# A change to a kernel

A Trainium2 kernel in raw Bass. Each change is traced through the code before it is run; then its result is given, and at the end why.

## The inputs

From the reference program:

~~~python
kernel_name = 'mk_adj_resnorm_d2_adj_r2_2f5a1f'
_drawn_inputs = setup_inputs
def setup_inputs(seed: int=0):
    np.random.seed(seed)
    _w = jnp.asarray
    def _rec_inputs():
        import jax
        import jax.numpy as jnp
        _gk = jax.random.key(seed)
        x = -9.806e-05 + 1 * jax.random.normal(jax.random.fold_in(_gk, 1), (4096, 64), jnp.float32)
        _a = jax.random.bernoulli(jax.random.fold_in(_gk, 2), 0.000488281, (4096, 4096))
        _a = jnp.logical_or(_a, jnp.swapaxes(_a, -1, -2))
        _a = jnp.logical_or(_a, jnp.eye(4096, dtype=bool))
        adj = _a.astype(jnp.int32)
        return (x, adj)
    x, adj = _rec_inputs()
    def _L0_gnn_setup():
        import jax, jax.numpy as jnp
        import numpy as np
        N = 4096
        D = 64
        NEG_INF = -9000000000000000.0
        LEAKY_SLOPE = 0.01
        key = jax.random.key(seed)
        k1, k2, k3 = jax.random.split(key, 3)
        h = jax.random.normal(k1, (N, D), dtype=jnp.float32)
        adj = jax.random.randint(k2, (N, N), 0, 2, dtype=jnp.int32)
        bound = float(np.sqrt(6.0 / (2 * D + 1)))
        a = jax.random.uniform(k3, (2 * D, 1), dtype=jnp.float32, minval=-bound, maxval=bound)
        return {'h': h, 'adj': adj, 'a': a}
    _L0_gnn_all = _L0_gnn_setup()
    _L0_gnn_in = {k: v for k, v in _L0_gnn_all.items() if k in ('a',)}
    del _L0_gnn_all
    def _L1_gnn_setup():
        import jax, jax.numpy as jnp
        import numpy as np
        ALPHA = 0.2
        NEG_INF = -9000000000000000.0
        key = jax.random.key(seed)
        k1, k2, k3, k4 = jax.random.split(key, 4)
        N, F_IN, F_OUT = (512, 64, 64)
        h = jax.random.normal(k1, (N, F_IN), dtype=jnp.float32)
        adj = jax.random.randint(k2, (N, N), 0, 2, dtype=jnp.int32)
        lim_W = 1.414 * np.sqrt(6.0 / (F_IN + F_OUT))
        W = jax.random.uniform(k3, (F_IN, F_OUT), minval=-lim_W, maxval=lim_W, dtype=jnp.float32)
        lim_a = 1.414 * np.sqrt(6.0 / (2 * F_OUT + 1))
        a = jax.random.uniform(k4, (2 * F_OUT, 1), minval=-lim_a, maxval=lim_a, dtype=jnp.float32)
        return {'h': h, 'adj': adj, 'W': W, 'a': a}
    _L1_gnn_all = _L1_gnn_setup()
    _L1_gnn_in = {k: v for k, v in _L1_gnn_all.items() if k in ('W', 'a')}
    del _L1_gnn_all
    return {'x': x, 'adj': adj, 'L0_gnn_a': _L0_gnn_in['a'], 'L1_gnn_W': _L1_gnn_in['W'], 'L1_gnn_a': _L1_gnn_in['a']}
def setup_inputs(seed=0):
    import zlib
    import numpy as np
    out = dict(_drawn_inputs(seed))
    spreads = {}
    factors = {}
    for name, (base, spread) in spreads.items():
        noise = np.random.default_rng([zlib.crc32(name.encode()), seed]).standard_normal(out[name].shape)
        drawn = base * np.exp(spread * noise) if base else spread * noise
        out[name] = jnp.asarray(drawn.astype(out[name].dtype))
    for name, factor in factors.items():
        out[name] = (out[name] * factor).astype(out[name].dtype)
    return out
~~~

## The kernel

This version passes the check below. Parts that the changes do not touch are left out, as marked.

~~~python
from contextlib import ExitStack
import concourse.bass as bass
from concourse import mybir
P = 128
N = 4096
F = 64
NQ = 8
TI = 4
KB = 8
NB = 4
ROWS = TI * P
KP = 2
NU = KB // KP
UW = KP * P
FD = F + 1
PD = F + 2
SPLIT = 3
WC = SPLIT * FD
SR = 8
MR = 4
SLOPE = (0.01, 0.2)
# ... lines 22 to 31 left out
LEAD = 2
LOOKS = (3, 5, 6)
LATE_LOOKS = (2, 4, 5, 6, 3)
# ... lines 35 to 41 stand in the diff
AX = mybir.AxisListType
F32 = mybir.dt.float32
BF16 = mybir.dt.bfloat16
# ... lines 45 to 51 left out
def fast_attention(nc, x, adj, a0, w1, a1, x1_dram, out, flag, stored):
    with ExitStack() as ctx:
        def sb(name, shape, dt):
            return ctx.enter_context(nc.sbuf_tensor(name, shape, dt))
        def ps(name, shape, dt):
            return ctx.enter_context(nc.psum_tensor(name, shape, dt))
        def sem(name):
            return ctx.enter_context(nc.semaphore(name))
        mask_t = sb("mask_t", [P, NQ, NU, TI * P], U32)
# ... lines 61 to 67 left out
        val = sb("val", [P, KB * NB, FD], F32)
        split = sb("split", [P, 2, NB, 2, 2, FD], F32)
        x_chunks = sb("x_chunks", [P, NQ * TI, F], F32)
# ... lines 71 to 74 left out
        ident = sb("ident", [P, P], F32)
        ones = sb("ones", [P, 1], F32)
        share = sb("share", [P, 1], F32)
        att1 = sb("att1", [F, 2], F32)
        proj = sb("proj", [P, 2, PD], F32)
# ... lines 80 to 85 stand in the diff
        acol = sb("acol", [P, 2, 2, NQ, TI], F32)
        stat = sb("stat", [P, 2], F32)
        gst = sb("gst", [2, 4], F32)
# ... lines 89 to 93 left out
        lone = sb("lone", [P, TI], F32)
        small = sb("small", [P, 6, TI], F32)
        bst = sb("bst", [P, TI, 6], F32)
# ... lines 97 to 103 stand in the diff
        wt = xout[0:F, :, :].rearrange("p t d -> p (t d)")[:, 0:P]
        acc = [ps(f"acc{t}", [P, 512], F32) for t in range(TI)]
        tb = ps("tb", [P, TI, P], F32)
        pg = ps("pg", [P, 512], F32)
        srcb = ps("srcb", [P, 2, 512], F32)
# ... lines 109 to 114 stand in the diff
        ones_set = sem("ones_set")
        ident_zero = sem("ident_zero")
        ident_set = sem("ident_set")
        ones_col = sem("ones_col")
        proj_zero = sem("proj_zero")
        wt_turned = sem("wt_turned")
        wt_copied = sem("wt_copied")
# ... lines 122 to 128 stand in the diff
        d_set = sem("d_set")
        looked = sem("looked")
        packed = sem("packed")
# ... lines 132 to 144 left out
        dcen_set = sem("dcen_set")
        b_set = sem("b_set")
# ... lines 147 to 179 left out
        out_end = sem("out_end")
        adj_v = adj.rearrange("(q p t) (u j) -> q u p t j", t=TI, p=P, u=NU)
# ... lines 182 to 188 stand in the diff
            return wmov[:, layer].rearrange("p (g b) c -> p g b c", b=NB)[:, i]
        def top_of(i):
            return parts_of(i).rearrange("p b s r c -> p (b s r c)").bitcast(BF16)\
                .rearrange("p (b s r c h) -> p b s r c h", b=NB, s=2, r=2, h=2)[:, :, :, :, :, 1]
# ... lines 193 to 195 left out
        mask_pairs = mask_t[:, :, :, :].rearrange("p q u i -> p (q u) i")
# ... lines 197 to 215 left out
        def is_first(q):
            return isinstance(q, int) and q == 0
        def is_second(q):
            return isinstance(q, int) and q == 1
# ... lines 220 to 240 left out
        def pair_ahead(layer, q, k):
            if layer == 1 or k % KP or is_last(q) and k == KB - KP or is_first(q) and k < KB - KP:
                return None
            return next_pair(q, k // KP)
        def mask_at(block):
# ... lines 246 to 257 stand in the diff
            return layer, q - 1, NQ * layer + q - 1
        def multiply(eng, ops, layer, i):
            n = NQ * layer + i
            g = i
            cs = slice(NB * g, NB * g + NB)
# ... lines 263 to 266 left out
            eng.wait_ge(b_set, b_lots(layer, g))
# ... lines 268 to 270 left out
            ops.tensor_tensor(parts_of(i)[:, :, :, 0, :], val[:, cs, :].unsqueeze(2).broadcast_to([P, NB, 2, FD]),
                              bcol[:, :, cs].rearrange("p s b -> p b s").unsqueeze(3).broadcast_to([P, NB, 2, FD]),
                              ALU.mult).then_inc(w_prod, 1)
        def epilogue_sums(eng, ops, layer, q, Q):
# ... lines 275 to 287 left out
            ops.tensor_tensor(num, num, tmp, ALU.add).then_inc(done, 1)
        def epilogue_empty_rows(eng, ops, layer, q, Q):
# ... lines 290 to 295 left out
            ops.tensor_tensor(den, num[:, :, F], zero_row, ALU.add).then_inc(done, 1)
            eng.wait_ge(mean_set, layer + 1)
            ops.tensor_tensor(tmpf, wide(zero_row, F), meanv[:, :].unsqueeze(1)
                                    .broadcast_to([P, TI, F]), ALU.mult).then_inc(done, 1)
            eng.wait_ge(done, base + 6)
            ops.tensor_tensor(numf, numf, tmpf, ALU.add).then_inc(done, 1)
        def epilogue_divide(eng, ops, layer, q, Q):
# ... lines 303 to 306 left out
            ops.tensor_tensor(numf, numf, wide(rden, F), ALU.mult).then_inc(done, 1)
            eng.wait_ge(done, base + 8)
            if layer == 1:
# ... lines 310 to 316 left out
                ops.tensor_scalar(tmpf, tmpf, -1.0, None, ALU.add).then_inc(done, 1)
                eng.wait_ge(done, base + 11)
                ops.tensor_tensor(numf, numf, tmpf, ALU.add).then_inc(done, 1)
                eng.wait_ge(done, base + 12)
            if layer == 0:
                ops.tensor_tensor(numf, numf, val[:, TI * q:TI * q + TI, 0:F], ALU.add).then_inc(done, 1)
            else:
                eng.wait_ge(res_landed, 16 * (q + 1))
                ops.tensor_tensor(numf, numf, resid[:, :, :], ALU.add).then_inc(done, 1)
        def epilogue_norm(eng, ops, layer, q, Q):
# ... lines 327 to 330 left out
            ops.tensor_scalar(var, mv[:, :, 1], EPS, None, ALU.add).then_inc(done, 1)
# ... lines 332 to 335 left out
        def epilogue_end(eng, ops, layer, q, Q):
# ... lines 337 to 345 left out
            ops.tensor_tensor(xout[:, :, :], numf, wide(rstd, F), ALU.mult).then_inc(done, 1)
        block = ctx.enter_context(nc.Block())
        @block.sync
# ... lines 349 to 354 stand in the diff
                sp.dma_start(att1[:, 1 - i:2 - i], a1[i * F:(i + 1) * F, :]).then_inc(w_landed, 16)
            def store(layer, q):
                sp.wait_ge(pdone[layer], EPI[layer] * (q + 1))
                sp.dma_start((x1_v if layer == 0 else out_v)[q], xout[:, :, :].rearrange("p t d -> p (t d)"))\
                    .then_inc(stored, 16)
            def load_resid(q):
                if later(q):
                    sp.wait_ge(pdone[1], EPI[1] * q - 4)
                sp.wait_ge(stored, 16 * NQ)
                sp.dma_start(resid[:, :, :].rearrange("p t d -> p (t d)"), x1_v[q]).then_inc(res_landed, 16)
# ... lines 365 to 369 left out
            all_supertiles(sp, body)
            sp.wait_ge(out_end, 1)
            sp.dma_start(out_v[NQ - 1], xout[:, :, :].rearrange("p t d -> p (t d)")).then_inc(stored, 16)
        @block.gpsimd
        def _(pool):
# ... lines 375 to 388 stand in the diff
                elif later(q):
                    pool.wait_ge(packed, pairs(q - 1, u))
# ... lines 391 to 418 stand in the diff
                done = before(layer, q)
                stages = {0: epilogue_sums, 1: epilogue_empty_rows, 2: epilogue_divide, 4: epilogue_norm,
                          5: epilogue_end}
                loads = {0: (0,), 3: (1,), 5: (2,), 6: (3,)} if layer == 0 and not (is_first(q) or is_last(q)) else {}
                groups = {}
                if layer == 0 and not (is_first(q) or is_second(q) or is_third(q)):
# ... lines 425 to 448 left out
            def add_values(g):
                pool.wait_ge(grp_set, 3 * g + 1)
                v = val[:, NB * g:NB * g + NB, 0:F]
                if g == 0:
                    nc.gpsimd.tensor_tensor(vsum[:, :, :], v[:, 0:2], v[:, 2:4], ALU.add).then_inc(val_summed, 1)
# ... lines 454 to 467 left out
            nc.gpsimd.tensor_tensor(lone_mean, wide(lone[:, :], F), meanv[:, :].unsqueeze(1).broadcast_to([P, TI, F]),
                                    ALU.mult).then_inc(lone_mean_set, 1)
            pool.wait_ge(var_end, 1)
            nc.gpsimd.tensor_tensor(rstd, var, mhalf, ALU.pow).then_inc(rstd_end, 1)
        @block.scalar
        def _(act):
# ... lines 474 to 499 stand in the diff
                if odd:
                    even_out(b, b_lots(1, g) - 1, g)
            def exps_of_s(layer, q0, q1):
                act.wait_ge(scen_set, s_lots(layer, q0))
                for side, scale in ((0, 1 - SLOPE[layer]), (1, SLOPE[layer] - 1)):
                    nc.scalar.activation(acol[:, layer, side, q0:q1, :].rearrange("p q t -> p (q t)"),
                                         scen[:, side, TI * q0:TI * q1], ACT.Exp, scale=scale).then_inc(a_set, 1)
            def keep_parts(layer, i):
                n = NQ * layer + i
                w = weights_of(layer, i).rearrange("p b (s c) -> p b s c", s=2)[:, :, :, 0:2 * FD]
                act.wait_ge(w_vec, WEIGH * n + 1)
                nc.scalar.copy(w, top_of(i).rearrange("p b s r c -> p b s (r c)")).then_inc(w_act, 1)
            def copy_turned(g):
# ... lines 513 to 516 left out
                nc.scalar.copy(xt[:, :, :], pg[:, 0:TI * F].rearrange("p (h i) -> p h i", i=P)).then_inc(xt_set, 1)
            def group_values(g):
# ... lines 519 to 521 left out
                vv = val[:, :, :].rearrange("p (g b) c -> p g b c", b=NB)
                dd = dcol[:, 1, :].rearrange("p (g b) -> p g b", b=NB)
                nc.scalar.copy(vv[:, g, :, 0:F], v[:, :, 0:F]).then_inc(grp_set, 1)
                nc.scalar.copy(dd[:, g, :], v[:, :, F]).then_inc(grp_set, 1)
                nc.scalar.copy(scol[:, 1, g, :], v[:, :, F + 1]).then_inc(grp_set, 1)
            def elu(q):
                act.wait_ge(pdone[1], EPI[1] * q + 9)
                nc.scalar.activation(tmp[:, :, 0:F], tmp[:, :, 0:F], ACT.Exp).then_inc(elu_exp, 1)
            def compare(layer, q, k):
                Q = NQ * layer + q
                u = KB * Q + k
# ... lines 533 to 539 stand in the diff
                for b in range(NB):
                    c = NB * k + b
                    ins = nc.scalar.activation(neg[:, k % SR, :, b], srcb[:, q % 2, :], ACT.Sign,
                                               bias=dcol[:, layer, c:c + 1])
                ins.then_inc(signs, 1)
            def body(layer, q):
                done = before(layer, q)
                for k in range(KB):
                    if layer == 1 and is_first(q) and k == KB - 1:
# ... lines 549 to 568 stand in the diff
                    if layer == 0 and is_last(q):
                        if k == 4:
                            exps_of_group(q - 2, 1)
                        if k == 5:
                            keep_parts(1, q - 3)
                    if layer == 1 and is_first(q):
# ... lines 575 to 597 left out
            nc.scalar.activation(tmp[:, :, 0:F], tmp[:, :, 0:F], ACT.Exp).then_inc(elu_exp, 1)
        @block.vector
        def _(dve):
            def look(n, made):
                dve.wait_ge(masked, made)
# ... lines 603 to 630 left out
            def find_max(layer, chunks):
                nc.vector.tensor_reduce(stat[:, 0:1], dcol[:, layer, 0:chunks], AX.X, ALU.max).then_inc(stat_set, 1)
            def spread_max(layer):
                dve.wait_ge(stat_turned, layer + 1)
                nc.vector.tensor_reduce(gst[0:1, 0:1], stat_bank(layer)[0:1, 0:P], AX.X, ALU.max).then_inc(gst_set, 1)
            def centre(layer, dst, src):
                dve.wait_ge(cmax_set, layer + 1)
                nc.vector.tensor_scalar(dst, src, cmax[:, layer, 0:1], ABOVE,
                                        ALU.subtract, ALU.min).then_inc(dcen_set, 1)
            def centre_group(g):
                centre(1, by_group(dcen)[:, g], by_group(dcol[:, 1, :])[:, g])
# ... lines 642 to 644 left out
            def clip_s(layer, q0, q1):
                flat, cs = scol[:, layer, q0:q1, :].rearrange("p q t -> p (q t)"), slice(TI * q0, TI * q1)
                nc.vector.tensor_scalar(scen[:, 0, cs], flat, cmax[:, layer, 0:1], 0.0, ALU.add, ALU.min)\
# ... lines 648 to 659 stand in the diff
                nc.vector.tensor_copy(scur[:, :], scol[:, layer, q, :]).then_inc(scur_set, 1)
            def weigh(layer, i):
                n = NQ * layer + i
# ... lines 663 to 671 left out
            def negative(layer, q, k):
# ... lines 673 to 675 left out
                if layer == 0:
                    dve.wait_ge(masked, k + 1 if is_first(q) else pieces(q, m))
# ... lines 678 to 689 left out
            def sum_parts(layer, q, Q, tiles=range(TI)):
# ... lines 691 to 694 left out
                for t in tiles:
# ... lines 696 to 699 left out
                    nc.vector.tensor_reduce(
                        part[:, t, :, :],
                        acc[t][:, 0:2 * WC].rearrange("p (s r c) -> p s c r", s=2, r=SPLIT),
                        AX.X, ALU.add).then_inc(acc_free, 1)
# ... lines 704 to 706 left out
            def take_stats(layer, q, Q):
# ... lines 708 to 710 left out
                dve.wait_ge(bn_part, TI * (Q + 1))
                apart(dve, q)
# ... lines 713 to 719 stand in the diff
                dve.wait_ge(looked, NU * NQ + 1)
                nc.vector.tensor_reduce(strange[:, :], odd[:, :], AX.X, ALU.max).then_inc(limits, 1)
# ... lines 722 to 726 left out
                nc.vector.tensor_reduce(ok[:, 0:1], lim[:, :, :].rearrange("p a b -> p (a b)"), AX.X, ALU.min)\
# ... lines 728 to 730 left out
            def set_flag():
                dve.wait_ge(ok_turned, 1)
                nc.vector.tensor_reduce(ok[0:1, 1:2], pg[0:1, P:2 * P], AX.X, ALU.min).then_inc(ok_set, 1)
                dve.wait_ge(ok_set, 3)
                nc.vector.tensor_scalar(flag[0:1, 0:1], ok[0:1, 1:2], 0.5, None, ALU.is_lt).then_inc(flag_set, 1)
            def take_mean(layer):
                dve.wait_ge(mean_ps, layer + 1)
                shares = pg[:, :] if layer == 0 else pg[:, 0:2 * F]
                nc.vector.tensor_reduce(meanv[:, :], shares.rearrange("p (c f) -> p f c", f=F), AX.X, ALU.add)\
                    .then_inc(mean_set, 1)
            def times(c0, c1, which, out):
# ... lines 742 to 773 stand in the diff
                done = before(1, 0)
                for k in range(KB):
# ... lines 776 to 802 left out
            def body(layer, q):
# ... lines 804 to 808 left out
                for k in range(KB):
# ... lines 810 to 818 left out
                    if layer == 0 and is_first(q) and k < KB - 1:
                        extract_single(k + 1)
                    if pair_ahead(layer, q, k):
                        pack(*pair_ahead(layer, q, k))
                    elif k and pair_ahead(layer, q, k - 1):
# ... lines 824 to 829 stand in the diff
                        if k == 2:
                            take_reciprocal(*done[0:2])
                        if k == 3:
                            take_stats(*done)
                    if layer == 0 and is_third(q) and k in LOOKS:
                        look(LOOKS.index(k), pieces(1, NU - 1))
                    if layer == 1 and not is_first(q):
                        if is_second(q) and k in sorted(LATE_LOOKS[:FEWER]):
                            look(len(LOOKS) + sorted(LATE_LOOKS[:FEWER]).index(k), pieces(NQ - 1, NU - 1))
                        if not (is_second(q) or is_last(q)) and k in LATE_LOOKS:
                            look(5 * q - 10 + len(LOOKS) + FEWER + sorted(LATE_LOOKS).index(k), pieces(NQ - 1, NU - 1))
# ... lines 841 to 844 left out
                    if layer == 1 and is_second(q) and k == 1:
                        take_mean(1)
# ... lines 847 to 870 stand in the diff
                        elif layer == 0:
                            set_scur(NQ, 1, 0)
                    if layer == 0 and is_third(q):
                        if k == 1:
                            dve.wait_ge(grp_set, 3 * CENTRES)
                            find_max(1, NB * CENTRES)
# ... lines 877 to 889 left out
            def finish():
# ... lines 891 to 894 left out
                def sum_tile(t):
# ... lines 896 to 899 left out
                    nc.vector.tensor_reduce(
                        part[:, t, :, :],
                        acc[t][:, 0:2 * WC].rearrange("p (s r c) -> p s c r", s=2, r=SPLIT),
                        AX.X, ALU.add).then_inc(tile_summed, 1)
                def add_sides(t):
                    dve.wait_ge(side_scaled, t + 1)
                    nc.vector.scalar_tensor_tensor(num[:, t, :], part[:, t, 1, :], acol[:, 1, 1, q, t:t + 1],
                                                   num[:, t, :], ALU.mult, ALU.add).then_inc(tile_added, 1)
# ... lines 908 to 916 left out
                nc.vector.tensor_tensor(den, num[:, :, F], lone[:, :], ALU.add).then_inc(rows_end, 1)
                dve.wait_ge(lone_mean_set, 1)
                nc.vector.tensor_tensor(numf, numf, lone_mean, ALU.add).then_inc(rows_end, 1)
# ... lines 920 to 923 left out
                nc.vector.tensor_tensor(numf, numf, wide(rden, F), ALU.mult).then_inc(rows_end, 1)
# ... lines 925 to 927 left out
                nc.vector.scalar_tensor_tensor(numf, numf, 0.0, resid[:, :, :], ALU.max, ALU.add).then_inc(rows_end, 1)
                dve.wait_ge(rows_end, 4)
                dve.wait_ge(elu_exp, NQ)
                nc.vector.scalar_tensor_tensor(numf, tmpf, -1.0, numf, ALU.add, ALU.add).then_inc(rows_end, 1)
                dve.wait_ge(rows_end, 5)
                for t in range(TI):
                    ins = nc.vector.bn_stats(bst[:, t, :], num[:, t, 0:F])
                ins.then_inc(rows_end, 1)
                dve.wait_ge(rows_end, 6)
                for t in range(TI):
                    ins = nc.vector.bn_aggr(mv[:, t, :], bst[:, t, :])
                ins.then_inc(rows_end, 1)
                dve.wait_ge(rows_end, 7)
                nc.vector.tensor_scalar(var, mv[:, :, 1], EPS, None, ALU.add).then_inc(var_end, 1)
# ... lines 942 to 945 left out
                nc.vector.tensor_tensor(xout[:, :, :], numf, wide(rstd, F), ALU.mult).then_inc(out_end, 1)
# ... lines 947 to 949 left out
        def _(pe):
            def turn_words(words, piece):
                if later(piece):
                    pe.wait_ge(masked, piece)
                for t in range(TI):
                    ins = nc.tensor.transpose(tb[:, t, :], words[:, t, :], ident[:, :])
                ins.then_inc(turned, 1)
            def turn_single(k):
                pe.wait_ge(adj_landed[k // KP][k % KP], 16)
# ... lines 959 to 962 left out
            def spread_rows(Q, bank):
# ... lines 964 to 968 left out
                for t in range(TI):
                    ins = nc.tensor.transpose(srcb[:, bank, t * P:(t + 1) * P], scur[:, t:t + 1].broadcast_to([P, P]),
                                              ident[:, :])
                ins.then_inc(spread, 1)
            def turn_stat(layer):
                pe.wait_ge(stat_set, layer + 1)
                nc.tensor.transpose(stat_bank(layer)[0:1, 0:P], stat[:, 0:1], ident[:, :]).then_inc(stat_turned, 1)
            def spread_stat(layer):
                pe.wait_ge(gst_set, layer + 1)
                nc.tensor.matmul(stat_bank(layer)[:, P:P + 1], ones[0:1, 0:1].broadcast_to([1, P]), gst[0:1, 0:1], start=True, stop=True)\
                    .then_inc(max_spread, 1)
            def turn_group(g):
# ... lines 981 to 985 left out
                if is_second(g):
                    pe.wait_ge(cmax_set, 2)
                apart(pe, g)
                for h in range(TI // 2):
                    ins = nc.tensor.transpose(pg[:, h * P:(h + 1) * P],
# ... lines 991 to 996 stand in the diff
                                           proj[:, :, :].rearrange("p t c -> p (t c)"), start=True, stop=True)
                ins.then_inc(projected, 1)
            def products(layer, q, k, between):
# ... lines 1000 to 1003 left out
                if is_first(q):
# ... lines 1005 to 1009 left out
                for t in range(TI):
# ... lines 1011 to 1015 left out
                    for b in range(NB):
                        c = NB * k + b
                        for side, m in enumerate((pos8[:, k % MR], neg8[:, k % SR])):
                            first = k == 0 and b == 0 and side == 0
                            last = k == KB - 1 and b == NB - 1 and side == 1
                            ins = nc.tensor.matmul(
                                acc[t][:, side * WC:(side + 1) * WC], m[:, t * P:(t + 1) * P, b],
                                wmov[:, layer, c, side * WC:(side + 1) * WC], start=first, stop=last, skip_group_check=True)
                    if k == KB - 1 and t < TI - 1:
                        ins.then_inc(acc_ready, 1)
                ins.then_inc(mm_done, 1)
            def one_tile(t, k):
                for b in range(NB):
                    c = NB * k + b
                    for side, m in enumerate((pos8[:, k % MR], neg8[:, k % SR])):
                        last = k == KB - 1 and b == NB - 1 and side == 1
                        ins = nc.tensor.matmul(
# ... lines 1033 to 1035 left out
            def last_two_steps():
# ... lines 1037 to 1042 left out
                    one_tile(t, KB - 1).then_inc(acc_ready, 1)
                one_tile(2, KB - 2)
                one_tile(2, KB - 1).then_inc(acc_ready, 1)
# ... lines 1046 to 1070 stand in the diff
                done = before(layer, q)
                for k in range(KB):
                    def between():
                        if layer == 0 and is_first(q) and k + LEAD < KB:
                            turn_single(k + LEAD)
# ... lines 1076 to 1082 stand in the diff
                                             start=True, stop=True).then_inc(mean_ps, 1)
                        if layer == 0 and is_third(q) and k == 2:
                            spread_stat(1)
# ... lines 1086 to 1090 left out
                        if layer == 1 and is_first(q) and k == 4:
# ... lines 1092 to 1097 left out
                    if layer == 1 and is_last(q) and k == 6:
                        pe.wait_ge(ok_set, 2)
                        nc.tensor.transpose(pg[0:1, P:2 * P], ok[:, 0:1], ident[:, :]).then_inc(ok_turned, 1)
# ... lines 1101 to 1111 left out
def general_attention(nc, x, adj, a0, w1, a1, out):
# ... lines 1113 to 1116 left out
    with ExitStack() as ctx:
        def sb(name, shape, dt):
            return ctx.enter_context(nc.sbuf_tensor(name, shape, dt))
        def sem(name):
            return ctx.enter_context(nc.semaphore(name))
# ... lines 1122 to 1125 left out
        ident = sb("g_ident", [P, P], F32)
# ... lines 1127 to 1147 left out
        spread_ps = ctx.enter_context(nc.psum_tensor("g_spread_ps", [P, TI, P], F32))
        turn_ps = ctx.enter_context(nc.psum_tensor("g_turn_ps", [P, 2, TI, P], F32))
        sum_ps = ctx.enter_context(nc.psum_tensor("g_sum_ps", [P, F], F32))
# ... lines 1151 to 1184 left out
        def _(sp):
            sp.dma_start(xg[:, 0], x.rearrange("(t p) d -> p t d", p=P)).then_inc(landed, 16)
# ... lines 1187 to 1189 left out
            sp.dma_start(wg[:, :], w1).then_inc(landed, 16)
            for layer in range(2):
                def row_tile(r):
                    n = R * layer + r
                    if not isinstance(n, int) or n > 0:
                        sp.wait_ge(tile_done, n)
                    sp.dma_start(adj_t[:, :], adj.rearrange("(t p) j -> t p j", p=P)[r]).then_inc(adj_landed, 16)
                    if layer == 1:
                        sp.wait_ge(tile_done, n + 1)
                        sp.dma_start(out.rearrange("(t p) d -> t p d", p=P)[r], o[:, :]).then_inc(stored, 16)
# ... lines 1200 to 1202 left out
            sp.wait_ge(stored, 16 * R)
        @block.gpsimd
        def _(pool):
            nc.gpsimd.memset(ident[:, :], 0.0).then_inc(ident_zero, 1)
# ... lines 1207 to 1215 left out
        def _(act):
            for layer in range(2):
                with act.Fori(0, R) as r:
# ... lines 1219 to 1221 left out
                    nc.scalar.activation(e[:, :], e[:, :], ACT.Exp, bias=nmax[:, :]).then_inc(exps, 1)
                    if layer == 1:
                        act.wait_ge(rows_done[1], ROW_STEPS[1] * r + 2)
                        nc.scalar.activation(low[:, :], low[:, :], ACT.Exp).then_inc(low_exp, 1)
        @block.tensor
        def _(pe):
            pe.wait_ge(constants, 2)
            pe.wait_ge(landed, 16 * 4)
            for layer in range(2):
                if layer == 1:
                    with pe.Fori(0, R) as c:
                        pe.wait_ge(chunk_copied, c + 1)
                        pe.nop(nofuse=True)
                        nc.tensor.transpose(xct_ps[:, :], xc[:, :], ident[:, :]).then_inc(chunk_turned, 1)
# ... lines 1236 to 1240 left out
                for g in range(G):
                    if layer or g:
                        pe.wait_ge(d_row_set, G * layer + g)
                    for t in range(TI):
                        c = TI * g + t
                        ins = nc.tensor.matmul(spread_ps[:, t, :], d_col[:, c:c + 1].broadcast_to([P, P]), ident[:, :],
                                               start=True, stop=True)
                    ins.then_inc(d_spread, 1)
                with pe.Fori(0, R) as r:
# ... lines 1250 to 1252 left out
                    def turn(g):
# ... lines 1254 to 1256 left out
                        for t in range(TI):
                            c = TI * g + t
                            ins = nc.tensor.transpose(turn_ps[:, g % 2, t, :], e[:, c * P:(c + 1) * P], ident[:, :])
                        ins.then_inc(w_turned, 1)
                    turn(0)
                    for g in range(G):
# ... lines 1263 to 1266 left out
                        for t in range(TI):
                            c = TI * g + t
                            ins = nc.tensor.matmul(sum_ps[:, :], pt[:, g % 2, t, :], values(layer)[:, c, :],
# ... lines 1270 to 1394 left out
~~~

## The check

Each version is built for the chip and then run in the instruction-level simulator with its race detector on. The run must end, and the outputs must be finite and agree with the reference within bounds. A version can fail by a data race, a semaphore race, a deadlock, NaN or inf, wrong values, a read of memory that it has not written, or a refusal by the build. The simulator fills memory that was never written with NaN and refuses most reads of bytes that still belong to an earlier tile. The race detector takes semaphore waits and drains, with what follows from them, as order. Queue order serves between TensorE's matmuls and transposes, except in the row-tile case below; on another engine it does not order a compute instruction's write after an earlier compute instruction's read, whatever the distance. It also counts as data races, when nothing orders them, two engines on one PSUM bank and 32-partition quadrant, reads included; two matmuls from different row tiles of one tiling mode into one bank and quadrant; and two Pool instructions in which different Q7 cores both read or both write the same 16 partitions, the cores being counted from each operand's start partition. A wait on an engine's compute instruction covers its earlier compute instructions. Most reads of SBUF or PSUM bytes last written under another tensor's name are refused, padding included.

## Change 1, to the kernel above

~~~diff
--- before.py
+++ after.py
@@ -35,7 +35,9 @@
 FEWER = 4
 WEIGH = 2
 XP = 4
-MEAN_STEPS = (2, 4)
+MEAN_STEPS = (4, 5, 6, 7)
+LOTS = ((0, 1), (1, 2), (2, 4))
+AT_W, AT_A, AT_D = 0, 128, 256
 SUMS = 0
 ALU = mybir.AluOpType
 ACT = mybir.ActivationFunctionType
@@ -80,6 +82,7 @@
         dcol = sb("dcol", [P, 2, KB * NB], F32)
         scol = sb("scol", [P, 2, NQ, TI], F32)
         scur = sb("scur", [P, TI], F32)
+        ablk = sb("ablk", [P, 4], F32)
         dcen = sb("dcen", [P, KB * NB], F32)
         scen = sb("scen", [P, 2, NQ * TI], F32)
         bcol = sb("bcol", [P, 2, KB * NB], F32)
@@ -97,7 +100,8 @@
         mv = sb("mv", [P, TI, 2], F32)
         def spare(q):
             return mask_t[:, q, :, :].rearrange("p u i -> p (u i)").bitcast(F32).rearrange("p (t d) -> p t d", d=F)
-        s_prod, d_prod = spare(NQ - 1), spare(NQ - 2)
+        s_prod, d_prod = spare(NQ - 1)[:, 0:2 * TI], spare(NQ - 1)[:, 2 * TI:4 * TI]
+        xt_all = mask_t[:, NQ - 2, :, :].rearrange("p u i -> p (u i)").bitcast(F32).rearrange("p (n i) -> p n i", i=P)
         spare_rows = resid[:, :, :].rearrange("p t d -> p (t d)")
         att0 = spare_rows[:, 0:2 * F].rearrange("p (s d) -> p s d", s=2)
         wl1 = spare_rows[:, 2 * F:3 * F]
@@ -109,6 +113,13 @@
         x_landed = [sem(f"x_landed{i}") for i in range(XP)]
         val_set = sem("val_set")
         a_landed = sem("a_landed")
+        ablk_zero = sem("ablk_zero")
+        ablk_landed = sem("ablk_landed")
+        share_set = sem("share_set")
+        x_turned = sem("x_turned")
+        xt_act = sem("xt_act")
+        xt_dve = sem("xt_dve")
+        sd_made = sem("sd_made")
         w_landed = sem("w_landed")
         adj_landed = [[sem(f"adj_landed{i}_{h}") for h in range(KP)] for i in range(NU)]
         res_landed = sem("res_landed")
@@ -122,7 +133,6 @@
         wa_ready = sem("wa_ready")
         proj_set = sem("proj_set")
         s_first = sem("s_first")
-        s_next = sem("s_next")
         d_mult = sem("d_mult")
         s_set = sem("s_set")
         proj_low = sem("proj_low")
@@ -182,7 +192,7 @@
         x_v = x.rearrange("(h q p t) d -> h p q (t d)", h=XP, t=TI, p=P)
         x1_v = x1_dram.rearrange("(q p t) d -> q p (t d)", t=TI, p=P)
         out_v = out.rearrange("(q p t) d -> q p (t d)", t=TI, p=P)
-        half, piece = NQ * TI // 2, NQ * TI // XP
+        piece = NQ * TI // XP
         def parts_of(i):
             return split[:, is_odd(i)]
         def weights_of(layer, i):
@@ -246,12 +256,14 @@
             return block // KP, block % KP
         def is_weak(g):
             return mask_at(g)[1] == 1
+        def lot_of(g):
+            return [NB * g < piece * h1 for h0, h1 in LOTS].index(True)
         def b_lots(layer, g):
             if layer == 0:
-                return 3 if is_weak(g) else 2
-            return 3 + 2 * (g + 1)
+                return 3 * lot_of(g) + (3 if is_weak(g) else 2)
+            return 3 * len(LOTS) + 2 * (g + 1)
         def s_lots(layer, q):
-            return 6 if layer else 2 if q < 2 else 4
+            return 4 if layer else 2
         def before(layer, q):
             if is_first(q):
                 return None if layer == 0 else (0, NQ - 1, NQ - 1)
@@ -349,6 +361,11 @@
         def _(sp):
             sp.dma_start(att0[:, :, :], a0.rearrange("(s d) o -> o s d", s=2).partition_broadcast(P)
                          .rearrange("p o s d -> p (o s) d")).then_inc(a_landed, 16)
+            sp.wait_ge(ablk_zero, 1)
+            for s in range(2):
+                for i in range(2):
+                    sp.dma_start(ablk[i * F:(i + 1) * F, 2 * s + i:2 * s + i + 1], a0[s * F:(s + 1) * F, :])\
+                        .then_inc(ablk_landed, 16)
             for i in range(2):
                 sp.dma_start(wl1[i * F:(i + 1) * F, :], w1).then_inc(w_landed, 16)
             for i in range(2):
@@ -375,14 +392,14 @@
             nc.gpsimd.memset(ident[:, :], 0.0).then_inc(ident_zero, 1)
             nc.gpsimd.memset(odd[:, :], 0).then_inc(looked, 1)
             nc.gpsimd.memset(ones[:, :], 1.0).then_inc(ones_set, 1)
-            nc.gpsimd.memset(share[:, :], 1.0 / N).then_inc(ones_set, 1)
+            nc.gpsimd.memset(ablk[:, :], 0.0).then_inc(ablk_zero, 1)
             nc.gpsimd.memset(mhalf, -0.5).then_inc(ones_set, 1)
             pool.wait_ge(ident_zero, 1)
             nc.gpsimd.affine_select(out=ident[:, :], in_=ident[:, :], compare_op=ALU.not_equal, fill=1.0,
                                     base=0, pattern=[[-1, P]], channel_multiplier=1).then_inc(ident_set, 1)
             nc.gpsimd.memset(val[:, :, F:FD], 1.0).then_inc(ones_col, 1)
             nc.gpsimd.memset(proj[:, :, :], 0.0).then_inc(proj_zero, 1)
-            pool.wait_ge(ones_set, 3)
+            pool.wait_ge(ones_set, 2)
             def load_adj(q, u):
                 if is_second(q):
                     pool.wait_ge(turned, KP * (u + 1))
@@ -391,28 +408,24 @@
                 for h in range(KP):
                     cs = slice(h * P * NB, (h + 1) * P * NB)
                     nc.gpsimd.dma_start(enc8[h][:, u, :, cs], adj_v[q, u][:, :, cs]).then_inc(adj_landed[u][h], 16)
-            pool.wait_ge(x_landed[0], 16)
+            pool.wait_ge(a_landed, 16)
             load_adj(0, 0)
             pool.wait_ge(x_landed[2], 16)
             load_adj(0, 1)
-            pool.wait_ge(w_landed, 16 * 4)
-            pool.wait_ge(proj_zero, 1)
-            for i in range(2):
-                nc.gpsimd.tensor_copy(proj[i * F:(i + 1) * F, i, 0:F], wl1[i * F:(i + 1) * F, :]).then_inc(proj_low, 1)
-                pool.wait_ge(proj_low, i + 1)
-            pool.wait_ge(a_landed, 16)
-            pool.wait_ge(x_landed[1], 16)
-            pool.wait_ge(d_mult, XP)
-            nc.gpsimd.tensor_tensor(s_prod[:, TI:half], x_chunks[:, TI:half],
-                                    att0[:, 0, :].unsqueeze(1).broadcast_to([P, half - TI, F]), ALU.mult)\
-                .then_inc(s_next, 1)
             load_adj(0, 2)
-            pool.wait_ge(val_set, 2)
             pool.wait_ge(ones_col, 1)
             for i in range(KB):
+                if NB * i % piece == 0:
+                    pool.wait_ge(val_set, NB * i // piece + 1)
                 multiply(pool, nc.gpsimd, 0, i)
                 if i == 0:
                     load_adj(0, NU - 1)
+                    pool.wait_ge(w_landed, 16 * 4)
+                    pool.wait_ge(proj_zero, 1)
+                    for j in range(2):
+                        nc.gpsimd.tensor_copy(proj[j * F:(j + 1) * F, j, 0:F], wl1[j * F:(j + 1) * F, :])\
+                            .then_inc(proj_low, 1)
+                        pool.wait_ge(proj_low, j + 1)
                 if i % KP == 1:
                     load_adj(1, i // KP)
             def body(layer, q):
@@ -474,26 +487,29 @@
             for h in range(XP):
                 act.dma_start(x_chunks[:, h * piece:(h + 1) * piece].rearrange("p (k b) d -> p k (b d)", b=NB), x_v[h])\
                     .then_inc(x_landed[h], 16)
-            act.wait_ge(x_landed[0], 16)
-            act.wait_ge(x_landed[1], 16)
-            nc.scalar.copy(val[:, 0:half, 0:F], x_chunks[:, 0:half]).then_inc(val_set, 1)
-            act.wait_ge(x_landed[2], 16)
-            act.wait_ge(x_landed[3], 16)
-            nc.scalar.copy(val[:, half:, 0:F], x_chunks[:, half:]).then_inc(val_set, 1)
-            act.wait_ge(wt_turned, 1)
-            nc.scalar.copy(wt[:, :], tb[0:F, 0, :]).then_inc(wt_copied, 1)
-            def exps_of_d(layer, c0, c1, n):
+            act.wait_ge(ones_set, 1)
+            nc.scalar.activation(share[:, :], ones[:, :], ACT.Copy, scale=1.0 / N).then_inc(share_set, 1)
+            for h in range(XP):
+                cs = slice(h * piece, (h + 1) * piece)
+                act.wait_ge(x_landed[h], 16)
+                nc.scalar.copy(val[:, cs, 0:F], x_chunks[:, cs]).then_inc(val_set, 1)
+            for h in range(1, XP - 1):
+                act.wait_ge(x_turned, h)
+                nc.scalar.copy(xt_all[:, TI * (h - 1):TI * h, :], acc[h][:, :].rearrange("p (n i) -> p n i", i=P))\
+                    .then_inc(xt_act, 1)
+            def exps_of_lot(n):
+                c0, c1 = (piece * h for h in LOTS[n])
                 act.wait_ge(dcen_set, n + 1)
                 nc.scalar.activation(bcol[:, 0, c0:c1], dcen[:, c0:c1], ACT.Exp).then_inc(b_set, 1)
-                nc.scalar.activation(bcol[:, 1, c0:c1], dcen[:, c0:c1], ACT.Exp, scale=SLOPE[layer])\
-                    .then_inc(b_set, 1)
+                nc.scalar.activation(bcol[:, 1, c0:c1], dcen[:, c0:c1], ACT.Exp, scale=SLOPE[0]).then_inc(b_set, 1)
+                even_out(bcol[:, :, c0:c1].rearrange("p s (g b) -> p s g b", b=NB)[:, :, 1::2, :], 3 * n + 2)
             def even_out(weak, sets, g=0):
                 act.wait_ge(b_set, sets)
                 apart(act, g)
                 nc.scalar.activation(weak, weak, ACT.Copy, scale=WEAKER).then_inc(b_set, 1)
             def exps_of_group(g, odd):
                 d, b = by_group(dcen), bcol[:, :, :].rearrange("p s (g b) -> p s g b", b=NB)[:, :, g]
-                act.wait_ge(dcen_set, g + 2)
+                act.wait_ge(dcen_set, g + 1 + len(LOTS))
                 apart(act, g)
                 nc.scalar.activation(b[:, 0], d[:, g], ACT.Exp)
                 nc.scalar.activation(b[:, 1], d[:, g], ACT.Exp, scale=SLOPE[1]).then_inc(b_set, 2 - odd)
@@ -533,7 +549,7 @@
                 if k == 0:
                     act.wait_ge(spread, Q + 1)
                 if layer == 0 and is_first(q):
-                    act.wait_ge(d_set, k // KP + 1)
+                    act.wait_ge(d_set, lot_of(k) + 1)
                 if later(u - SR + 1):
                     act.wait_ge(mm_done, u - SR + 1)
                 apart(act, q)
@@ -549,20 +565,19 @@
                         copy_turned(NQ - 1)
                         group_values(NQ - 1)
                         exps_of_group(NQ - 1, 1)
+                    if layer == 0 and is_first(q) and k == 0:
+                        exps_of_lot(0)
                     compare(layer, q, k)
                     if layer == 0 and is_first(q):
-                        if k == 0:
-                            exps_of_d(0, 0, KB * NB, 0)
-                        else:
-                            if k == 1:
-                                even_out(bcol[:, :, :].rearrange("p s (g b) -> p s g b", b=NB)[:, :, 1::2, :], 2)
-                            keep_parts(0, k - 1)
+                        if k in (1, 3):
+                            exps_of_lot(k // KP + 1)
+                        keep_parts(0, k)
+                        if k == 2:
+                            act.wait_ge(wt_turned, 1)
+                            act.wait_ge(s_set, 4)
+                            nc.scalar.copy(wt[:, :], pg[0:F, AT_W:AT_W + P]).then_inc(wt_copied, 1)
                         if k == 6:
-                            exps_of_s(0, 0, 2)
-                    if layer == 0 and is_second(q) and k == 0:
-                        keep_parts(0, KB - 1)
-                    if layer == 0 and is_second(q) and k == KB - 1:
-                        exps_of_s(0, 2, NQ)
+                            exps_of_s(0, 0, NQ)
                     if layer == 0 and not (is_first(q) or is_second(q) or is_last(q)):
                         if k == 6:
                             exps_of_group(q - 2, is_odd(q))
@@ -648,12 +663,23 @@
                     .then_inc(scen_set, 1)
                 nc.vector.tensor_scalar(scen[:, 1, cs], flat, cmax[:, layer, 0:1], 0.0, ALU.add, ALU.max)\
                     .then_inc(scen_set, 1)
-            def sum_s(q0, q1, sums):
-                dve.wait_ge(s_next, 1)
-                dve.wait_ge(s_first, 2 if q1 == NQ else 1)
-                nc.vector.tensor_reduce(scol[:, 0, q0:q1, :].rearrange("p q t -> p (q t)"), s_prod[:, TI * q0:TI * q1],
-                                        AX.X, ALU.add).then_inc(s_set, 1)
-                dve.wait_ge(s_set, sums)
+            def sum_s(q):
+                cs = slice(TI * q, TI * q + TI)
+                times(TI * q, TI * q + TI, 0, s_prod).then_inc(s_first, 1)
+                dve.wait_ge(s_first, q + 1)
+                nc.vector.tensor_reduce(scol[:, 0, q, :], s_prod[:, cs], AX.X, ALU.add).then_inc(s_set, 1)
+            def take_pieces(n):
+                h0, h1 = LOTS[n]
+                c0, c1 = piece * h0, piece * h1
+                made = pg[:, AT_D + 2 * (c0 - piece):AT_D + 2 * (c1 - piece)].rearrange("p (n s j) -> p s n j", s=2, j=2)
+                dve.wait_ge(sd_made, h1 - 1)
+                for col, s, done in ((dcol[:, 0, c0:c1], 1, d_set),
+                                     (scol[:, 0].rearrange("p q t -> p (q t)")[:, c0:c1], 0, s_set)):
+                    nc.vector.tensor_copy(col.rearrange("p (n j) -> p n j", j=2), made[:, s]).then_inc(done, 1)
+            def centre_lot(n):
+                c0, c1 = (piece * h for h in LOTS[n])
+                dve.wait_ge(d_set, n + 1)
+                centre(0, dcen[:, c0:c1], dcol[:, 0, c0:c1])
             def set_scur(Q, layer, q):
                 if later(Q):
                     dve.wait_ge(spread, Q)
@@ -713,7 +739,7 @@
                 for t in range(TI):
                     nc.vector.bn_aggr(mv[:, t, :], bst[:, t, :]).then_inc(bn_done, 1)
             def find_limits(layer):
-                dve.wait_ge(dcen_set, NQ + 1 if layer else 1)
+                dve.wait_ge(dcen_set, len(LOTS) + NQ * layer)
                 for i, op in enumerate((ALU.min, ALU.max)):
                     nc.vector.tensor_reduce(lim[:, i, layer:layer + 1], dcen[:, :], AX.X, op).then_inc(limits, 1)
             def judge():
@@ -742,32 +768,22 @@
                 return nc.vector.tensor_tensor(out[:, c0:c1], x_chunks[:, c0:c1], over_rows(att0[:, which, :], c1 - c0),
                                                ALU.mult)
             dve.wait_ge(a_landed, 16)
-            def sum_d(h):
-                dve.wait_ge(d_mult, h + 1)
-                cs = slice(h * piece, (h + 1) * piece)
-                nc.vector.tensor_reduce(dcol[:, 0, cs], d_prod[:, cs], AX.X, ALU.add).then_inc(d_set, 1)
             dve.wait_ge(x_landed[0], 16)
             times(0, piece, 1, d_prod).then_inc(d_mult, 1)
-            times(0, TI, 0, s_prod).then_inc(s_first, 1)
-            sum_d(0)
-            dve.wait_ge(s_first, 1)
-            nc.vector.tensor_reduce(scol[:, 0, 0, :], s_prod[:, 0:TI], AX.X, ALU.add).then_inc(s_set, 1)
+            dve.wait_ge(d_mult, 1)
+            nc.vector.tensor_reduce(dcol[:, 0, 0:piece], d_prod[:, :], AX.X, ALU.add).then_inc(d_set, 1)
+            dve.wait_ge(d_set, 1)
+            find_max(0, piece)
+            sum_s(0)
             dve.wait_ge(s_set, 1)
             set_scur(0, 0, 0)
-            for h in range(1, XP):
-                dve.wait_ge(x_landed[h], 16)
-                times(h * piece, (h + 1) * piece, 1, d_prod).then_inc(d_mult, 1)
-                sum_d(h)
-            dve.wait_ge(d_set, XP)
-            find_max(0, KB * NB)
-            dve.wait_ge(proj_zero, 1)
-            dve.wait_ge(wa_ready, 1)
-            for i in range(2):
-                nc.vector.tensor_copy(proj[i * F:(i + 1) * F, i, F:PD], tb[i * F:(i + 1) * F, 1, 0:2])\
-                    .then_inc(proj_set, 1)
             spread_max(0)
+            sum_s(1)
             take_max(0)
-            centre(0, dcen[:, :], dcol[:, 0, :])
+            centre_lot(0)
+            dve.wait_ge(x_turned, XP - 1)
+            nc.vector.tensor_copy(xt_all[:, TI * (XP - 2):TI * (XP - 1), :],
+                                  acc[XP - 1][:, :].rearrange("p (n i) -> p n i", i=P)).then_inc(xt_dve, 1)
             extract_single(0)
             weigh(0, 0)
             def change_layers():
@@ -824,6 +840,9 @@
                         extract(*pair_ahead(layer, q, k - 1))
                     if done is not None and k == SUMS:
                         sum_parts(*done, range(TI // 2, TI))
+                    if layer == 0 and is_first(q) and k < len(LOTS) - 1:
+                        take_pieces(k + 1)
+                        centre_lot(k + 1)
                     if layer == 0 and is_first(q) and k < KB - 1:
                         weigh(0, k + 1)
                     if done is not None and done[0] == 0:
@@ -847,24 +866,20 @@
                     if layer == 1 and is_second(q) and k == 3:
                         find_limits(1)
                     if layer == 0 and is_first(q):
-                        if k == 1:
-                            sum_s(1, 2, 2)
                         if k == 4:
-                            clip_s(0, 0, 2)
+                            dve.wait_ge(s_set, 4)
+                            clip_s(0, 0, NQ)
+                        if k == 3:
+                            dve.wait_ge(proj_zero, 1)
+                            dve.wait_ge(wa_ready, 1)
+                            for i in range(2):
+                                nc.vector.tensor_copy(proj[i * F:(i + 1) * F, i, F:PD],
+                                                      pg[i * F:(i + 1) * F, AT_A:AT_A + 2]).then_inc(proj_set, 1)
                     if layer == 0 and is_second(q):
                         if k == 1:
                             take_mean(0)
-                        if k == 2:
-                            sum_s(2, 4, 3)
                         if k == 3:
-                            dve.wait_ge(val_set, 2)
                             find_limits(0)
-                        if k == 4:
-                            times(half, NQ * TI, 0, s_prod).then_inc(s_first, 1)
-                        if k == 5:
-                            sum_s(4, NQ, 4)
-                        if k == 6:
-                            clip_s(0, 2, NQ)
                     if k == 2:
                         if not is_last(q):
                             set_scur(Q + 1, layer, q + 1)
@@ -991,6 +1006,8 @@
                                               xout[:, 2 * h:2 * h + 2, :].rearrange("p t d -> p (t d)"), ident[:, :])
                 ins.then_inc(rows_turned, 1)
             def project_group(g):
+                if is_first(g):
+                    pe.wait_ge(proj_low, 2)
                 pe.wait_ge(xt_set, g + 1)
                 for h in range(TI // 2):
                     ins = nc.tensor.matmul(pg[:, 2 * h * PD:2 * (h + 1) * PD], xt[:, h, :],
@@ -1046,25 +1063,42 @@
                 one_tile(3, KB - 2).then_inc(mm_done, 1)
                 one_tile(3, KB - 1).then_inc(mm_done, 1)
             def mean_pass(h):
-                pe.wait_ge(x_landed[h], 16)
+                if h == 0:
+                    pe.wait_ge(share_set, 1)
+                    pe.wait_ge(proj_set, 2)
+                    pe.wait_ge(s_set, 4)
+                    pe.wait_ge(x_landed[0], 16)
                 ins = nc.tensor.matmul(pg[:, :], share[:, :].broadcast_to([P, P]), x_chunks[:, h * piece:(h + 1) * piece],
                                        start=h == 0, stop=h == XP - 1)
                 if h == XP - 1:
                     ins.then_inc(mean_ps, 1)
-            pe.wait_ge(ones_set, 3)
-            mean_pass(0)
+            def turn_piece(h):
+                pe.wait_ge(x_landed[h], 16)
+                for n in range(TI):
+                    c = h * piece + 2 * n
+                    ins = nc.tensor.transpose(acc[h][:, n * P:(n + 1) * P],
+                                              x_chunks[:, c:c + 2, :].rearrange("p t d -> p (t d)"), ident[:, :])
+                ins.then_inc(x_turned, 1)
+            def project_piece(h):
+                if h < XP - 1:
+                    pe.wait_ge(xt_act, h)
+                else:
+                    pe.wait_ge(xt_dve, 1)
+                for n in range(TI * (h - 1), TI * h):
+                    ins = nc.tensor.matmul(pg[:, AT_D + 4 * n:AT_D + 4 * n + 4], xt_all[:, n, :], ablk[:, :],
+                                           start=True, stop=True)
+                ins.then_inc(sd_made, 1)
+            pe.wait_ge(ones_set, 2)
             pe.wait_ge(ident_set, 1)
-            pe.wait_ge(w_landed, 16 * 4)
-            nc.tensor.transpose(tb[0:F, 0, :], wl1[:, :], ident[:, :]).then_inc(wt_turned, 1)
+            turn_piece(1)
+            turn_stat(0)
+            turn_piece(2)
+            spread_stat(0)
             spread_rows(0, 0)
-            pe.wait_ge(wt_copied, 1)
-            nc.tensor.matmul(tb[:, 1, 0:2], wt[:, :], att1[:, :], start=True, stop=True).then_inc(wa_ready, 1)
-            turn_stat(0)
-            spread_stat(0)
-            pe.wait_ge(proj_set, 2)
-            pe.wait_ge(proj_low, 2)
+            turn_piece(3)
             turn_single(0)
-            mean_pass(1)
+            pe.wait_ge(ablk_landed, 16 * 4)
+            project_piece(1)
             turn_single(1)
             def body(layer, q):
                 Q = NQ * layer + q
@@ -1076,7 +1110,17 @@
                         elif pair_ahead(layer, q, k):
                             turn_pair(*pair_ahead(layer, q, k))
                         if layer == 0 and is_first(q) and k in MEAN_STEPS:
-                            mean_pass(XP - len(MEAN_STEPS) + MEAN_STEPS.index(k))
+                            mean_pass(MEAN_STEPS.index(k))
+                        if layer == 0 and is_first(q) and k == 0:
+                            pe.wait_ge(s_set, 3)
+                            pe.wait_ge(w_landed, 16 * 4)
+                            nc.tensor.transpose(pg[0:F, AT_W:AT_W + P], wl1[:, :], ident[:, :]).then_inc(wt_turned, 1)
+                            project_piece(2)
+                            project_piece(3)
+                        if layer == 0 and is_first(q) and k == 2:
+                            pe.wait_ge(wt_copied, 1)
+                            nc.tensor.matmul(pg[:, AT_A:AT_A + 2], wt[:, :], att1[:, :], start=True, stop=True)\
+                                .then_inc(wa_ready, 1)
                         if layer == 1 and is_second(q) and k == 0:
                             pe.wait_ge(val_summed, 2 * NQ - 1)
                             nc.tensor.matmul(pg[:, 0:2 * F], share[:, :].broadcast_to([P, P]), vsum[:, :, :],
~~~

### Trace

1. The hunks, in order.
- Constants: `MEAN_STEPS=(4,5,6,7)`, `LOTS`, `pg` columns 0, 128, 256.
- New `ablk` [128,4].
- `s_prod`, `d_prod`: 8 rows each in `mask_t[:,7]`; `xt_all` [128,16,128] in `mask_t[:,6]`.
- Seven new semaphores; `s_next` and `half` removed.
- `lot_of`, `b_lots`, `s_lots` recounted.
- SP: four DMAs into `ablk`.
- Pool: `ablk` memset replaces `share`'s; `ones_set` totals 2; `val_set` per piece; `proj` copies follow `multiply(0)`.
- ACT: writes `share`, four `val` copies, `acc[1..2]` to `xt_all`, `exps_of_lot`, `wt` from `pg`, `keep_parts(0,k)`, one `exps_of_s` in layer 0.
- DVE: `sum_s`, `take_pieces`, `centre_lot`, `find_limits` count, maximum over 8 chunks, `acc[3]` copy, `proj` copies at k=3, `clip_s` at k=4.
- PE: `proj_low` wait moved, `turn_piece`, `project_piece`, `wt` work and mean passes in `pg`.

2. Arithmetic. `piece`=8. `turn_piece(h)` puts chunks 8h+2n and 8h+2n+1 on partitions (t d). `ablk[i*64:(i+1)*64, 2s+i]` holds `a0[s]`, the rest is zero. Column 2s+i is therefore chunk 8h+2n+i times `a0[s]`, which matches `(n s j)`. Lot 1 reads columns 256..272 (n=0..3), lot 2 reads 272..304 (n=4..11), exactly what `AT_D+4n` writes. `wt` takes 0..128 and the `att1` product 128..130, disjoint.

3. `ablk`. Pool's memset raises `ablk_zero`, SP waits for it, and PE waits `ablk_landed` 64, the total of four DMAs. All bytes are written before `project_piece(1)`.

4. Do two engines meet on the `pg` bank? The Trainium skill, "PSUM — Partial Sum Buffer", says disjoint columns of one bank and quadrant still collide, so every hand-over up to the mean passes is checked.
- `project_piece(1)`, then `sd_made` 1, then `take_pieces(1)`.
- `s_set` runs `sum_s(0)`=1, `sum_s(1)`=2, lot 1=3, lot 2=4; the `s` copy is the later of each pair. PE's `wait_ge(s_set, 3)` precedes the `wl1` transpose and pieces 2 and 3.
- `take_pieces(2)` waits `sd_made` 4-1=3, raised after all of those writes.
- ACT's `wt` copy waits `wt_turned` and `s_set` 4.
- PE's matmul waits `wt_copied`; DVE waits `wa_ready`; `mean_pass(0)` waits `proj_set` 2.
The chain has no gap.

5. Written-bits. Every small matmul has `start=True, stop=True`; a start clears bits, not data, so the `wt` transpose survives pieces 2 and 3. The mean group runs h=0..3 at k=4..7 with `start=h == 0`, and no printed `pg` write falls inside it. `take_mean(0)` waits `mean_ps`.

6. `acc[1..3]`. ACT waits `x_turned` 1 and 2, DVE waits 3. Do the first `products` overwrite them too early? ACT's copies precede `compare(0,0,0)` and `keep_parts(0,0)`; DVE's precedes `extract_single(0)`. PE also waits `xt_act` 1 directly before the body. The waits in `products` are left out; its operands come from those later instructions, and a wait on them covers the copies. `first` clears the bank's bits, so side 1 overwrites the transposed data. `stat_bank` is left out.

7. Aliases. `xt_all` rows 0..3 are read after `xt_act` 1, rows 4..7 after `xt_act` 2, rows 8..11 after `xt_dve`; all are under `mask_t`'s name. DVE's `sd_made` 3 wait orders PE's last read before later mask writes by DVE. `d_prod[:, :]` is 8 rows, all written by `times(0,8,...)`. `sum_s(1)` uses rows 4..8 of `s_prod`, within piece 0 of x.

8. Counts.
- `lot_of`: g=0,1→0; 2,3→1; 4..7→2.
- `b_set` per lot is two exps plus `even_out`: 3, 6, 9. `b_lots(0,g)` = 2,3,5,6,8,9,8,9 with odd g weak. Lots start on even groups, so `1::2` picks the odd ones. Layer 1 starts at 9+2(g+1).
- `dcen_set` is 3 after layer 0's lots; `exps_of_group` waits g+4, `find_limits` 3 and 11.
- `d_set` reaches 3; `compare` waits 1,1,2,2,3,3,3,3.
- `scen_set` is 2, then 4, equal to `s_lots`. The waits on `a_set`, whose total drops from 6 to 4, are left out.
- `val_set`: Pool waits 1,2,3,4 at i=0,2,4,6, covering chunks 4i..4i+7.

9. Removed waits. `sum_s` lost `wait_ge(s_set, sums)`. `set_scur(1,0,1)` at k=2 reads `scol[:,0,1]` from `sum_s(1)`. `centre_lot(1)` waits `d_set` 2, raised by a later DVE instruction, which covers it. `set_scur(2,...)` comes after `wait_ge(s_set, 4)`. `proj_set` 2 is now waited in `mean_pass(0)` and `proj_low` 2 in `project_group(0)`. `x_landed[1..3]` are waited in `turn_piece`, `x_landed[0]` in `mean_pass(0)`. `find_limits(0)` reads only `dcen`, so the dropped `val_set` wait guards nothing there.

10. Q7 cores. The j=1 `proj` copy starts at partition 64, so core 0 handles 64..79, which `multiply(0)` gave to core 4. j=0 starts at partition 0, aligned with `multiply(0)`. `wait_ge(proj_low, 1)` covers both earlier instructions, and `wait_ge(proj_low, 2)` fences `multiply(1)`. `act.wait_ge(ones_set, 1)` is met by the first of two increments from one engine, the `ones` memset.

11. Is there a cycle?
- Prologue: `find_max`, `turn_stat`, `spread_max`, `spread_stat`, `take_max`, `centre_lot(0)`, `exps_of_lot(0)`, `multiply(0)`, `weigh(0,0)` form a line. `turn_piece(3)` needs only `spread_rows(0,0)` and x.
- DVE k=0 needs `sd_made` 1 from PE's prologue; PE k=0 then gets `s_set` 3.
- DVE k=1 needs `sd_made` 3 from PE k=0; `weigh(0,2)` needs `b_set` 5 from ACT k=1, which needs `dcen_set` 2 from DVE k=0.
- ACT k=2 needs DVE k=1 and PE k=0; PE k=2 needs ACT k=2.
- DVE k=3 needs `b_set` 8 (ACT k=3, `dcen_set` 3 from DVE k=1) and `wa_ready` (PE k=2).
- Pool i=5 waits `turned` 6 from PE k=3, before DVE k=5 needs `multiply(6)`. The last trip needs `b_set` 9, already reached.
Each wait points to an earlier step.

12. Values. The centre is now the maximum of 8 chunks, so later chunks can exceed it. The same `cmax` is subtracted from d and added to s, so it cancels unless `ABOVE` clips. `find_limits(0)` takes the maximum of all 32 `dcen` columns for the flag. The value of `ABOVE` is left out. The new operands are fp32, SBUF into PSUM on PE, and PSUM is read only by ACT and DVE.

13. Weighing. No printed line gives a race, a cycle or an unwritten read. The riskiest new access is the shared `pg` bank, closed by `pe.wait_ge(s_set, 3)`, `act.wait_ge(s_set, 4)` and `pe.wait_ge(proj_set, 2)`. The remaining doubt lies in `stat_bank(0)` and the `a_set` waits, both left out. The version is expected to pass.

Verdict before the run: it passes the check (chance of passing: 77 in 100).

### Result

The version passed the check. It also gave the right result on a Trainium2 chip.

## Why change 1 passed

A near version failed with a data race:

~~~text
PsumBankConflict: PSUM bank conflict (core 0): PE WRITE(pg) and the earlier DVE READ(pg) both use PSUM bank 5, partitions 0-31, and nothing orders them: the earlier instruction is DVE instruction #20 and engine PE is only synchronized with DVE instructions through #18.
Prior Instruction I-1786 : DVE TensorCopy out=[dt.float32@scol_set+8:[[64, 128], [1, 8]]] in=[dt.float32@pg_set+256:[[512, 128], [4, 4], [1, 2]]]  update:S[s_set]++1
[cut]
~~~

From that version to this one:

~~~diff
--- before.py
+++ after.py
@@ -575,4 +575,5 @@
                         if k == 2:
                             act.wait_ge(wt_turned, 1)
+                            act.wait_ge(s_set, 4)
                             nc.scalar.copy(wt[:, :], pg[0:F, AT_W:AT_W + P]).then_inc(wt_copied, 1)
                         if k == 6:
@@ -1112,8 +1113,9 @@
                             mean_pass(MEAN_STEPS.index(k))
                         if layer == 0 and is_first(q) and k == 0:
+                            pe.wait_ge(s_set, 3)
+                            pe.wait_ge(w_landed, 16 * 4)
+                            nc.tensor.transpose(pg[0:F, AT_W:AT_W + P], wl1[:, :], ident[:, :]).then_inc(wt_turned, 1)
                             project_piece(2)
                             project_piece(3)
-                            pe.wait_ge(w_landed, 16 * 4)
-                            nc.tensor.transpose(pg[0:F, AT_W:AT_W + P], wl1[:, :], ident[:, :]).then_inc(wt_turned, 1)
                         if layer == 0 and is_first(q) and k == 2:
                             pe.wait_ge(wt_copied, 1)
~~~

After the change four jobs of the first trips share `pg`, a single 512-column fp32 PSUM bank: the `wl1` transpose at `AT_W`, the `att1` product at `AT_A` and the projections at `AT_D`, all new there, and the mean passes, which used it before. PE writes it while DVE and ACT read it. The Trainium skill, "PSUM — Partial Sum Buffer", states the deciding rule: two engines on one bank and quadrant collide even on disjoint columns, reads included.

The weakest point is PE's step k=0. `take_pieces(1)` reads columns 256..272, while `project_piece(2)` and `project_piece(3)` write 272..304 and the transpose writes 0..128. The near version lacked `pe.wait_ge(s_set, 3)`. Its message names the earlier access, I-1786: DVE's copy from `pg_set+256` into `scol_set+8`, eight values, raising `s_set`. That is the second copy of lot 1, the third increment after `sum_s(0)` and `sum_s(1)`. The PE write is cut from the message; it is likely the first matmul of `project_piece(2)`, which came first there. The added wait names exactly that increment and, being on the later copy, covers the `dcol` copy too.

The second added line, `act.wait_ge(s_set, 4)`, orders ACT's `wt` read after DVE's lot 2 reads of the same bank; no run of a version lacking only that line is shown. The diff also moves the transpose ahead of the two projections, so that `sd_made` 3, for which `take_pieces(2)` waits, is raised after the transpose has written. Message and skill page agree, and the chip run gave the right result.

The trace in hindsight. Step 4 decided it: it followed every hand-over of `pg` up to the mean passes and named both waits that the near version lacked. Step 11's "`turn_piece(3)` needs only `spread_rows(0,0)` and x" leaves unsaid that `spread_rows(0,0)` itself follows `turn_stat(0)` and `spread_stat(0)` in PE's order; no cycle results. Step 6 rested on left-out lines (`products` waits, `stat_bank`), step 8 on the `a_set` waits, step 11 on `weigh`'s waits, step 12 on `ABOVE`. The pass settles these for the test's inputs: no race on `acc` or `stat_bank(0)`, no hang, values within bounds with the maximum taken over 8 chunks.

To carry over. When a change packs several results into disjoint columns of one PSUM bank, list every access by PE, DVE and ACT in order. Check that each hand-over between engines has a wait that covers the previous engine's last access, reader against reader included.
